# A change to a kernel

A Trainium2 kernel in Tile. Each change is traced through the code before it is run; then its result is given, and at the end why.

## The reference

~~~python
import numpy as np
import jax
import jax.numpy as jnp
def _softmax(x, axis=-1):
    return jax.nn.softmax(x, axis=axis)
def _gelu(x):
    return jax.nn.gelu(x, approximate=True)
def _silu(x):
    return jax.nn.silu(x)
def _sigmoid(x):
    return jax.nn.sigmoid(x)
def _layernorm(x, axis=-1, eps=1e-05):
    m = jnp.mean(x, axis=axis, keepdims=True)
    v = jnp.var(x, axis=axis, keepdims=True)
    return (x - m) / jnp.sqrt(v + eps)
def _scatter_add(tgt, idx, src, axis=0):
    return tgt.at[idx].add(src)
def _segment_sum(src, seg, n):
    return jax.ops.segment_sum(src, seg, n)
kernel_name = 'mk_gnn_preln_d1_gnn_r8_5a7bb6'
def setup_inputs(seed: int=0):
    np.random.seed(seed)
    _w = jnp.asarray
    def _rec_inputs():
        import jax
        import jax.numpy as jnp
        _gk = jax.random.key(seed)
        x = 0.0001712 + 1 * jax.random.normal(jax.random.fold_in(_gk, 1), (12500, 16), jnp.float32)
        src = jax.random.randint(jax.random.fold_in(_gk, 2), (400000,), 0, 12500, jnp.int32)
        dst = jax.random.randint(jax.random.fold_in(_gk, 3), (400000,), 0, 12500, jnp.int32)
        _o = jnp.argsort(dst, stable=True)
        src = src[_o]
        dst = dst[_o]
        edge_attr_8 = 0.000714719 + 1.00021 * jax.random.normal(jax.random.fold_in(_gk, 11), (400000, 8), jnp.float32)
        return (x, src, dst, edge_attr_8)
    x, src, dst, edge_attr_8 = _rec_inputs()
    def _L0_gnn_setup():
        import jax, jax.numpy as jnp
        import numpy as np
        N_NODES = 6250
        N_EDGES = 50000
        D = 16
        E_FEAT = 8
        N_LAYERS = 3
        BN_EPS = 1e-05
        def _nnconv(x, src, dst, edge_attr, ew, eb, rw, rb):
            W = (edge_attr @ ew + eb).reshape(edge_attr.shape[0], x.shape[1], rw.shape[1])
            xj = x[src]
            msg = jnp.einsum('ei,eio->eo', xj, W)
            agg = jax.ops.segment_sum(msg, dst, num_segments=x.shape[0])
            return agg + x @ rw + rb
        def _batchnorm(x, gamma, beta):
            mean = jnp.mean(x, axis=0)
            var = jnp.mean(jnp.square(x - mean), axis=0)
            return (x - mean) * jax.lax.rsqrt(var + BN_EPS) * gamma + beta
        key = jax.random.key(seed)
        ks = jax.random.split(key, 12)
        x = jax.random.normal(ks[0], (N_NODES, D), dtype=jnp.float32)
        edge_index = jax.random.randint(ks[1], (2, N_EDGES), 0, N_NODES, dtype=jnp.int64)
        edge_attr = jax.random.normal(ks[2], (N_EDGES, E_FEAT), dtype=jnp.float32)
        s = 0.1
        edge_w = jax.random.normal(ks[3], (N_LAYERS, E_FEAT, D * D), dtype=jnp.float32) * s
        edge_b = jax.random.normal(ks[4], (N_LAYERS, D * D), dtype=jnp.float32) * s
        root_w = jax.random.normal(ks[5], (N_LAYERS, D, D), dtype=jnp.float32) * s
        root_b = jax.random.normal(ks[6], (N_LAYERS, D), dtype=jnp.float32) * s
        bn_gamma = jnp.ones((N_LAYERS - 1, D), dtype=jnp.float32)
        bn_beta = jnp.zeros((N_LAYERS - 1, D), dtype=jnp.float32)
        pred_w = jax.random.normal(ks[7], (D, D), dtype=jnp.float32) * s
        pred_b = jax.random.normal(ks[8], (D,), dtype=jnp.float32) * s
        return {'x': x, 'edge_index': edge_index, 'edge_attr': edge_attr, 'edge_w': edge_w, 'edge_b': edge_b, 'root_w': root_w, 'root_b': root_b, 'bn_gamma': bn_gamma, 'bn_beta': bn_beta, 'pred_w': pred_w, 'pred_b': pred_b}
    _L0_gnn_all = _L0_gnn_setup()
    _L0_gnn_in = {k: v for k, v in _L0_gnn_all.items() if k in ('edge_w', 'edge_b', 'root_w', 'root_b', 'bn_gamma', 'bn_beta', 'pred_w', 'pred_b')}
    del _L0_gnn_all
    return {'x': x, 'src': src, 'dst': dst, 'edge_attr_8': edge_attr_8, 'L0_gnn_edge_w': _L0_gnn_in['edge_w'], 'L0_gnn_edge_b': _L0_gnn_in['edge_b'], 'L0_gnn_root_w': _L0_gnn_in['root_w'], 'L0_gnn_root_b': _L0_gnn_in['root_b'], 'L0_gnn_bn_gamma': _L0_gnn_in['bn_gamma'], 'L0_gnn_bn_beta': _L0_gnn_in['bn_beta'], 'L0_gnn_pred_w': _L0_gnn_in['pred_w'], 'L0_gnn_pred_b': _L0_gnn_in['pred_b']}
def reference(x, src, dst, edge_attr_8, L0_gnn_edge_w, L0_gnn_edge_b, L0_gnn_root_w, L0_gnn_root_b, L0_gnn_bn_gamma, L0_gnn_bn_beta, L0_gnn_pred_w, L0_gnn_pred_b):
    import jax
    import jax.numpy as jnp
    def _L0_gnn_ref(x, edge_index, edge_attr, edge_w, edge_b, root_w, root_b, bn_gamma, bn_beta, pred_w, pred_b):
        import jax, jax.numpy as jnp
        import numpy as np
        N_NODES = 6250
        N_EDGES = 50000
        D = 16
        E_FEAT = 8
        N_LAYERS = 3
        BN_EPS = 1e-05
        def _nnconv(x, src, dst, edge_attr, ew, eb, rw, rb):
            W = (edge_attr @ ew + eb).reshape(edge_attr.shape[0], x.shape[1], rw.shape[1])
            xj = x[src]
            msg = jnp.einsum('ei,eio->eo', xj, W)
            agg = jax.ops.segment_sum(msg, dst, num_segments=x.shape[0])
            return agg + x @ rw + rb
        def _batchnorm(x, gamma, beta):
            mean = jnp.mean(x, axis=0)
            var = jnp.mean(jnp.square(x - mean), axis=0)
            return (x - mean) * jax.lax.rsqrt(var + BN_EPS) * gamma + beta
        src, dst = (edge_index[0], edge_index[1])
        h = x
        for i in range(N_LAYERS - 1):
            h = _nnconv(h, src, dst, edge_attr, edge_w[i], edge_b[i], root_w[i], root_b[i])
            h = _batchnorm(h, bn_gamma[i], bn_beta[i])
            h = jax.nn.relu(h)
        h = _nnconv(h, src, dst, edge_attr, edge_w[-1], edge_b[-1], root_w[-1], root_b[-1])
        h = jax.nn.relu(h)
        return h @ pred_w + pred_b
    edge_index = jnp.stack([src, dst])
    h = jnp.maximum(_layernorm(x, axis=-1), 0.0)
    x = x + _L0_gnn_ref(h, edge_index, edge_attr_8, L0_gnn_edge_w, L0_gnn_edge_b, L0_gnn_root_w, L0_gnn_root_b, L0_gnn_bn_gamma, L0_gnn_bn_beta, L0_gnn_pred_w, L0_gnn_pred_b)
    return x
_drawn_inputs = setup_inputs
def setup_inputs(seed=0):
    import zlib
    import numpy as np
    out = dict(_drawn_inputs(seed))
    spreads = {'L0_gnn_bn_gamma': (1.0, 0.2), 'L0_gnn_bn_beta': (0.0, 0.1)}
    factors = {'L0_gnn_root_b': 7.314}
    for name, (base, spread) in spreads.items():
        noise = np.random.default_rng([zlib.crc32(name.encode()), seed]).standard_normal(out[name].shape)
        drawn = base * np.exp(spread * noise) if base else spread * noise
        out[name] = jnp.asarray(drawn.astype(out[name].dtype))
    for name, factor in factors.items():
        out[name] = (out[name] * factor).astype(out[name].dtype)
    return out
~~~

## The kernel

This version passes the check below. Parts that the changes do not touch are left out, as marked.

~~~python
from contextlib import ExitStack
import concourse.bass as bass
import concourse.tile as tile
from concourse import mybir
from concourse.bass import ds
from concourse.masks import make_identity
from concourse._compat import with_exitstack
FP = mybir.dt.float32
BF = mybir.dt.bfloat16
F16 = mybir.dt.float16
FR = mybir.dt.float32r
F8 = mybir.dt.float8e4
# ... lines 13 to 15 left out
AX = mybir.AxisListType
DVE = mybir.EngineType.DVE
PSUM = bass.MemoryType.PSUM
DRAM = bass.MemoryType.DRAM
P = 128
TU = 14
W = 64
BP = 125
CB = 4
RB = 25
Q = 4
QC = 4
ROOT = 32
QB = 3
NBKT = 33
BP2 = 17
NT = NBKT + 1
NH = 17
BH, BL = 4, 9
REC = 28
PG_STEP = 7
FINE = (0, 2)
SPREAD = 24
# ... lines 39 to 45 stand in the diff
@with_exitstack
def kernel_body(
    ctx: ExitStack,
    tc: tile.TileContext,
    x: bass.AP,
# ... lines 51 to 62 left out
):
    nc = tc.nc
    N, D = x.shape
    E, F = edge_attr.shape
    L = edge_w.shape[0]
    FD = F * D
    NC = N // BP
    NB = NC // CB
    EPS = 1e-5
    PQ = P // Q
    CQ = NC // Q
    STEPS = [(c, min(QC, CQ - c)) for c in range(0, CQ, QC)]
    UE = P * TU
    NBU = 2 * GROUPS
# ... lines 77 to 79 left out
    NU = NBU + NPU + (1 if TAIL else 0)
    assert N == BP * CB * NB and FD == P and NC == QB * NBKT + 1
    assert E == E0 + NPU * UE + TAIL * P and 4 * BH * W <= 1024
    const = ctx.enter_context(tc.tile_pool(name="const", bufs=1))
    dram = ctx.enter_context(tc.tile_pool(name="dram", bufs=1, space=DRAM))
    ident = const.tile([P, P], FP, name="ident")
    make_identity(nc, ident)
    def iota(name, shape, pattern, dtype, base=0, mult=0):
# ... lines 88 to 102 left out
    hx = const.tile([ROOT + D, N + W], FP, name="hx")
    hT = hx[:D]
    nodes = hx[:, :N].rearrange("d (p c) -> d p c", c=NC)
    h3 = const.tile([BP, NC, 3, D], BF, name="h3")
# ... lines 107 to 111 left out
    miscs = const.tile([P, GROUPS], I32, name="miscs")
    ctrl = const.tile([P, 2 * NU + 4], I32, name="ctrl")
    base_of, more_of, turns_of = 0, NU, 2 * NU
    ew = const.tile([FD, L, D], FP, name="ew")
    eb = const.tile([D, L, D], FP, name="eb")
    whole_w = const.tile([ROOT + D, L, PQ], FP, name="whole_w")
    gamma = const.tile([P, L - 1], FP, name="gamma")
    beta = const.tile([P, L - 1], FP, name="beta")
    alike = const.tile([P, Q, PQ], FP, name="alike")
    pw = const.tile([P, Q, D], FP, name="pw")
    pb = const.tile([P, D], FP, name="pb")
    tables = [dram.tile([N, D], FP, name=f"table{i}") for i in range(L)]
    halves = [(0, NH, NH), (NH, NT, NT - NH - 1)]
    sel_d = [[dram.tile([BP, QB, n, P], F8, name=f"sel{g}_{k}")
              for k, (_, _, n) in enumerate(halves)] for g in range(GROUPS)]
    seg_d = [dram.tile([P, NT, W], BF, name=f"seg{g}") for g in range(GROUPS)]
    attr_d = [dram.tile([P, NT, F], FP, name=f"attr{g}") for g in range(GROUPS)]
    spread = [g >= GROUPS - SPREAD for g in range(GROUPS)]
    SLOTS = W * NT
    spread_d = [[dram.tile([SLOTS + 1, ROW], FP, name=f"spread{g}_{s}") for s in range(2)]
                if spread[g] else None for g in range(GROUPS)]
    zeros_d = dram.tile([SLOTS, ROW], FP, name="zeros")
    v_d = [dram.tile([NBKT, P], F16, name=f"v{g}") for g in range(GROUPS)]
    x_rows = x.rearrange("(p c) d -> p c d", c=NC)
    out_rows = out.rearrange("(p c) d -> p c d", c=NC)
# ... lines 137 to 147 left out
    def to_root(pool, ps, layer, b):
        rows = pool.tile([BP, CB, D], FP, name="root_rows", bufs=2)
        nc.sync.dma_start(rows, tables[layer].rearrange("(p c) d -> p c d", c=NC)[
            :, b * CB:(b + 1) * CB, :])
        pr = ps.tile([ROOT + D, CB, BP], FP, name="pr", tag="pt", bufs=2)
        for j in range(CB):
            nc.tensor.matmul(pr[ROOT:, j, :], rows[:, j, :], ident[:BP, :BP], start=True,
# ... lines 155 to 157 left out
    def split(rows, rest, c0, c1):
        r = rows[:, c0:c1, :]
        rest = rest[:, c0:c1, :]
        nc.scalar.copy(h3[:, c0:c1, 0, :], r)
        nc.vector.tensor_sub(rest, r, h3[:, c0:c1, 0, :])
        nc.scalar.copy(h3[:, c0:c1, 1, :], rest)
        nc.vector.tensor_sub(h3[:, c0:c1, 2, :], rest, h3[:, c0:c1, 1, :])
    def row_blocks():
        return [slice(c, c + RB) for c in range(0, NC, RB)]
    def write_table(rows, layer, cs):
        nc.sync.dma_start(tables[layer].rearrange("(p c) d -> p c d", c=NC)[:, cs, :],
                          rows[:, cs, :])
# ... lines 170 to 173 left out
    nc.gpsimd.memset(beta, 0.0)
    nc.gpsimd.memset(pw, 0.0)
    nc.scalar.copy(whole_w[:D, :, :D], ident[:D, :D].unsqueeze(1).to_broadcast([D, L, D]))
    with tc.tile_pool(name="first", bufs=1) as first, \
            tc.tile_pool(name="psf", bufs=2, space=PSUM) as psf:
        dsts = first.tile([P, NU, TU], I32, name="dsts")
        whole = NBU + NPU
        cut = whole // 2
        nc.sync.dma_start(dsts[:, :cut, :], dst_u[:, :cut, :])
        nc.scalar.dma_start(dsts[:, cut:whole, :], dst_u[:, cut:, :])
        if TAIL:
            nc.sync.dma_start(dsts[:, whole, :TAIL], dst_tail)
        xt = first.tile([BP, NC, D], FP, name="xt")
# ... lines 187 to 191 left out
        with nc.allow_non_contiguous_dma(reason="small weights"):
# ... lines 193 to 196 left out
            for j in range(Q):
                at = slice(j * PQ, j * PQ + D)
                nc.scalar.dma_start(gamma[at], bn_gamma.rearrange("l o -> o l"))
                nc.scalar.dma_start(beta[at], bn_beta.rearrange("l o -> o l"))
                nc.scalar.dma_start(pw[at, j], pred_w)
            nc.scalar.dma_start(pb, pred_b.rearrange("(a o) -> a o", a=1).broadcast_to([P, D]))
        zeros = first.tile([W, NT * ROW], FP, name="zeros_s")
# ... lines 204 to 206 left out
        nc.vector.memset(alike, 0.0)
        for j in range(Q):
            nc.vector.tensor_add(alike, alike, ident[:, j * PQ:(j + 1) * PQ].unsqueeze(
                1).to_broadcast([P, Q, PQ]))
        nc.gpsimd.affine_select(out=above, in_=ones, pattern=[[1, P]], base=0,
                                channel_multiplier=-1, compare_op=ALU.is_gt, fill=0.0)
        nc.vector.scalar_tensor_tensor(tri, ident, -4096.0, above, ALU.mult, ALU.add)
        to = first.tile([P, NU, TU], FP, name="to")
        nc.vector.tensor_copy(to[:, :whole, :], dsts[:, :whole, :])
# ... lines 216 to 248 left out
        stat = first.tile([BP, NC], FP, name="stat")
        rstd = first.tile([BP, NC], FP, name="rstd")
        sq = first.tile([BP, NC, D], FP, name="sq")
# ... lines 252 to 269 left out
    class Sort:
# ... lines 271 to 275 left out
        def start(self):
            pool, us, g = self.pool, self.us, self.g
            ext, bkt, _, _ = self.nums
# ... lines 279 to 317 left out
        def ranks(self, s):
# ... lines 319 to 334 left out
            pm = self.ps.tile([P, 2, TU + 1], FP, name="pm", tag="pt", bufs=2)
# ... lines 336 to 341 left out
        def places(self):
            pool, us, rank = self.pool, self.us, self.rank
            _, _, row, col = self.nums
            flat = [P, 2, TU]
            over, pm = self.over, self.pm
            bad = badu[:, 2 * self.g:2 * self.g + 2]
            nc.vector.tensor_scalar(bad, pm[:, :, TU], float(W), BAD, ALU.is_gt, ALU.mult)
            if self.spread:
# ... lines 350 to 354 left out
                far = pool.tile(flat, FP, name="far", bufs=2)
# ... lines 356 to 368 left out
            far = pool.tile(flat, FP, name="far", bufs=2)
# ... lines 370 to 391 left out
        def scatter(self):
            def one(s, t):
# ... lines 394 to 398 left out
        def pick(self, half):
            pool = self.pool
            flat = slice(half, 2 * TU, 2)
# ... lines 402 to 408 left out
            rec = self.rec[:, flat].rearrange("p t (b c) -> p t b c", c=2)
            for b in range(BL):
                nc.vector.tensor_tensor(
                    pd[:, :, b], self.dig[:, flat, b].unsqueeze(2).to_broadcast(shape), rec,
                    ALU.mult)
            self.ops = getattr(self, "ops", []) + [(oh, pd)]
        def move(self, half):
            pool = self.pool
            if half == 0:
                self.moved = self.ps.tile([P, 2, 512], FP, name="moved")
# ... lines 419 to 436 left out
        def keep(self):
# ... lines 438 to 454 left out
            nc.vector.scalar_tensor_tensor(v, blk, float(P), lo, ALU.mult, ALU.add)
            nc.vector.tensor_sub(v, v, firsts[:, :NT])
            nc.vector.scalar_tensor_tensor(miscs[:, g:g + 1], lo[:, NBKT:], float(NC),
                                           blk[:, NBKT:], ALU.mult, ALU.add)
            pv = self.ps.tile([NBKT, P], FP, name="pv", tag="pt", bufs=2)
# ... lines 460 to 465 left out
            for t0, t1, _ in halves:
# ... lines 467 to 472 left out
        def selectors(self, k):
            pool, g = self.pool, self.g
            t0, _, n = halves[k]
            vb = pool.tile([BP, n, P], F16, name="vb", tag="vb", bufs=1)
            nc.sync.dma_start(
                vb.rearrange("p t s -> p (t s)"),
                v_d[g][t0:t0 + n, :].rearrange("t s -> (t s)").rearrange(
                    "(a n) -> a n", a=1).broadcast_to([BP, n * P]))
            for q in range(QB):
                sel = pool.tile([BP, n, P], BF, name="sel_k", tag="sel_k", bufs=2)
                nc.vector.tensor_scalar(sel, vb, lanes[:BP, q:q + 1], None, ALU.is_equal)
                sel8 = pool.tile([BP, n, P], F8, name="sel8", tag="sel8", bufs=2)
                nc.scalar.activation(sel8, sel, AF.Copy, saturate=False)
                nc.sync.dma_start(sel_d[g][k][:, q], sel8)
    def numbers(pool, g0, g1):
        n = (g1 - g0) * 2
        shape = [P, n, TU]
# ... lines 490 to 502 left out
        floor_over(lo, s, tmp, NC)
        nc.vector.scalar_tensor_tensor(blk, lo, -float(NC), s, ALU.mult, ALU.add)
        floor_over(bkt, blk, tmp, QB)
        floor_over(s, bkt, tmp, BL)
        nc.vector.scalar_tensor_tensor(col, s, -float(BL), bkt, ALU.mult, ALU.add)
        nc.vector.tensor_scalar(row, s, float(W), 4096.0, ALU.mult, ALU.add)
        units = slice(2 * g0, 2 * g1)
        nc.vector.scalar_tensor_tensor(
            bkt, wide[:, units].unsqueeze(2).to_broadcast(shape), BAD, bkt, ALU.mult, ALU.add)
# ... lines 512 to 515 left out
    def outer(z, attr, feats):
        T = z.shape[1]
        nc.vector.tensor_mul(
            z[:, :, :F, :],
            attr.unsqueeze(3).to_broadcast([P, T, F, D]),
            feats.unsqueeze(2).to_broadcast([P, T, F, D]),
        )
    class Layer:
        def __init__(self, layer, pool, ps, first):
            self.layer, self.pool, self.ps, self.first = layer, pool, ps, first
            self.later = []
        def new(self):
            return self.ps.tile([P, 2, FD + D], FP, name="sums", bufs=1 if self.first else 3)
        def pt(self, shape, name):
            return self.ps.tile(shape, FP, name=name, tag="pt", bufs=2)
        def add(self, sums, at_of, n, parts=1):
            layer, pool = self.layer, self.pool
            s = pool.tile([P, FD + D], FP, name="s", bufs=2)
            st = pool.tile([P, 2, P], FP, name="st", bufs=2)
            nc.scalar.copy(s[:n], sums[:n, 0])
            if parts == 2:
                nc.vector.tensor_add(s[:n], s[:n], sums[:n, 1])
            def turn():
                pt = self.pt([P, 2, P], "pst")
                nc.tensor.transpose(pt[:, 0, :n], s[:n, :FD], ident[:n, :n])
                nc.tensor.transpose(pt[:D, 1, :n], s[:n, FD:], ident[:n, :n])
                nc.scalar.copy(st[:, 0, :n], pt[:, 0, :n])
                nc.scalar.copy(st[:D, 1, :n], pt[:D, 1, :n])
            def put():
                po = self.pt([D, P], "po")
                nc.tensor.matmul(po[:, :n], ew[:, layer, :], st[:, 0, :n], start=True, stop=False)
                nc.tensor.matmul(po[:, :n], eb[:, layer, :], st[:D, 1, :n], start=False,
                                 stop=True)
                for k, at in enumerate(at_of()):
                    window = hT[:, ds(at, W)]
                    nc.vector.tensor_add(window, window, po[:, k * W:(k + 1) * W])
            return [turn, put]
        def bases(self, u, n):
            _, values = nc.values_load_multi_w_load_instructions(
                ctrl[0:1, base_of + u:base_of + u + n], engines=[DVE], min_val=0, max_val=N - 1,
                skip_runtime_bounds_check_because=IN_RANGE)
            return values
        def gather(self, z, idx):
            nc.gpsimd.indirect_dma_start(
                out=z, out_offset=None, in_=tables[self.layer],
                in_offset=bass.IndirectOffsetOnAxis(ap=idx, axis=0))
    class Selected:
        def __init__(self, lay, g, j, mates):
            self.lay, self.g, self.j, self.mates = lay, g, j, mates
# ... lines 565 to 569 left out
            self.fine = not lay.first and j in FINE
        def load(self):
            lay, g, pool = self.lay, self.g, self.lay.pool
            if self.j == 0:
                self.mates["attr"] = pool.tile([P, NT, F], FP, name="attr", bufs=2)
                nc.sync.dma_start(self.mates["attr"], attr_d[g])
            a, b = self.a - self.t0, self.b - self.t0
            n = min(self.b, NBKT) - self.a
            self.sel = pool.tile([BP, QB, n, P], F8, name="sel", tag="sel", bufs=2 if lay.first else 3)
# ... lines 579 to 587 stand in the diff
            self.px = lay.ps.tile([P, nt, 3, D], FP, name="px", bufs=2 if lay.first else 3)
            for t in range(nt):
                for q in range(QB):
                    nc.tensor.matmul(
                        self.px[:, t].rearrange("p s d -> p (s d)"),
# ... lines 593 to 595 left out
        def multiply(self):
            nt = self.px.shape[1]
            self.z = z = self.lay.pool.tile([P, nt, F + 1, D], FP, name="z", tag="z",
                                            bufs=3 if self.lay.first else 5)
            nc.vector.tensor_reduce(z[:, :, F, :], self.px.rearrange("p t s d -> p t d s"),
                                    AX.X, ALU.add)
            outer(z, self.mates["attr"][:, self.a:self.a + nt, :], z[:, :, F])
            if self.b == NT:
                far = self.mates["far"]
                outer(far, self.mates["attr"][:, NBKT:, :], far[:, :, F])
            if self.fine:
                self.z2 = self.lay.pool.tile([P, self.b - self.a, 2, FD + D], FR, name="z2",
                                             tag="z2", bufs=2)
                nc.scalar.copy(self.z2[:, :, 0, :], z.rearrange("p t f d -> p t (f d)"))
        def refine(self):
            self.seg = self.lay.masks[self.fine].pop(0)
            self.lay.masks[self.fine].append(self.seg)
            for s in range(2):
                rows = slice(s * W, (s + 1) * W)
                nc.scalar.copy(self.seg[rows, :self.b - self.a, s], self.segb[rows])
            if self.fine:
                nc.vector.tensor_sub(self.z2[:, :, 1, :],
                                     self.z.rearrange("p t f d -> p t (f d)"),
                                     self.z2[:, :, 0, :])
        def scatter(self):
            lay = self.lay
            if self.j == 0:
                self.mates["sums"] = lay.new()
            sums = self.mates["sums"]
            for t in range(self.a, self.b):
                if self.fine:
                    to, z = sums, self.z2[:, t - self.a]
                else:
                    to, z = sums[:, 0], self.z[:, t - self.a] if t < NBKT else (
                        self.mates["far"][:, 0])
                nc.tensor.matmul(to, self.seg[:, t - self.a].rearrange("p s w -> p (s w)"),
# ... lines 632 to 635 left out
            return lay.add(sums, lambda: lay.bases(2 * self.g, 2), P,
                           2 if FINE and not lay.first else 1)
    class Gathered:
        def __init__(self, lay, us, t0, mates):
            self.lay, self.us, self.t0, self.mates = lay, us, t0, mates
            self.sizes = [TU if u < NPU else TAIL for u in us]
            self.last = t0 + PG_STEP >= TU
# ... lines 643 to 648 stand in the diff
                self.mates["ea"] = []
                for u in self.us:
                    ea = pool.tile([P, TU * F], FP, name="ea", bufs=3 if self.lay.first else 6)
                    if u < NPU:
                        nc.sync.dma_start(ea, ea_u[:, NBU + u, :])
                    else:
                        nc.sync.dma_start(ea[:, :TAIL * F], ea_tail)
                    self.mates["ea"].append(ea.rearrange("p (t f) -> p t f", f=F))
            self.x, self.z = [], []
            for k, u in enumerate(self.us):
                T = min(self.t0 + PG_STEP, self.sizes[k]) - self.t0
# ... lines 660 to 666 stand in the diff
                self.x.append(xg)
        def select(self):
            pass
        def refine(self):
            pass
        def multiply(self):
            while self.gathers:
                self.gathers.pop(0)()
            self.seg = []
            for k, u in enumerate(self.us):
                xg = self.x[k]
                if xg is None:
                    self.z.append(None)
                    self.seg.append(None)
                    continue
                T = xg.shape[1]
                z = self.lay.pool.tile([P, T, F + 1, D], FP, name="zg", tag="zg",
                                       bufs=3 if self.lay.first else 4)
                self.z.append(z)
                outer(z, self.mates["ea"][k][:, self.t0:self.t0 + T, :], xg)
                nc.scalar.copy(z[:, :, F, :], xg)
                seg = self.lay.pool.tile([P, T, W], FP, name="seg", tag="segg", bufs=2 if self.lay.first else 4)
                c = u * TU + self.t0
                nc.vector.tensor_tensor(
                    seg, win.unsqueeze(1).to_broadcast([P, T, W]),
                    rel[:, c:c + T].unsqueeze(2).to_broadcast([P, T, W]), ALU.is_equal)
                self.seg.append(seg)
        def scatter(self):
            lay = self.lay
            if self.t0 == 0:
                self.mates["sums"] = lay.new()
            sums = self.mates["sums"]
# ... lines 699 to 707 left out
            if not self.last:
                return []
            n = len(self.us)
            return lay.add(sums, lambda: lay.bases(NBU + self.us[0], n), n * W)
    def further(lay, u0, count, which, T, e0, w0):
        pool = lay.pool
        width = P * T
        cut = slice(e0, e0 + count * width)
        s_v = src[cut].rearrange("(u p t) -> u p t", p=P, t=T)
        d_v = dst[cut].rearrange("(u p t) -> u p t", p=P, t=T)
        e_v = edge_attr[cut, :].rearrange("(u p t) f -> u p (t f)", p=P, t=T)
        turns = nc.values_load(ctrl[0:1, turns_of + which:turns_of + which + 1], min_val=0,
                               max_val=count, skip_runtime_bounds_check_because=IN_RANGE)
        with tc.For_i(0, turns) as g:
            more = nc.values_load(ctrl[0:1, ds(g + (more_of + u0), 1)], min_val=0,
                                  max_val=(N - 1) // W + 1,
                                  skip_runtime_bounds_check_because=IN_RANGE)
            base = nc.values_load(ctrl[0:1, ds(g + (base_of + u0), 1)], engines=[DVE],
                                  min_val=0, max_val=N - 1,
                                  skip_runtime_bounds_check_because=IN_RANGE)
            idx = pool.tile([P, T], I32, name="idx", tag="idx")
            nc.sync.dma_start(idx, s_v[ds(g, 1)].rearrange("u p t -> (u p) t"))
            far_i = pool.tile([P, T], I32, name="far_i", tag="far_i")
            nc.sync.dma_start(far_i, d_v[ds(g, 1)].rearrange("u p t -> (u p) t"))
            ea = pool.tile([P, T * F], FP, name="ea_f", tag="ea_f")
            nc.sync.dma_start(ea, e_v[ds(g, 1)].rearrange("u p t -> (u p) t"))
            ea = ea.rearrange("p (t f) -> p t f", f=F)
            far = pool.tile([P, T], FP, name="far", tag="far")
            nc.vector.tensor_copy(far, far_i)
            first_of = pool.tile([P, 1], FP, name="first_of", tag="first_of")
            nc.vector.tensor_scalar_add(first_of, base1[:, ds(g + u0, 1)], float(w0 * W) + 1.0)
            nc.vector.tensor_sub(far, far, first_of.to_broadcast([P, T]))
            z = pool.tile([P, T, F + 1, D], FP, name="z_f", tag="z_f")
            for j in range(T):
                lay.gather(z[:, j, F, :], idx[:, j:j + 1])
            outer(z, ea, z[:, :, F])
            with tc.For_i(0, more) as w:
                seg = pool.tile([P, T, W], FP, name="seg_f", tag="seg_f")
                nc.vector.tensor_tensor(
                    seg, win.unsqueeze(1).to_broadcast([P, T, W]),
                    far.unsqueeze(2).to_broadcast([P, T, W]), ALU.is_equal)
                sums = lay.new()
                for j in range(T):
                    nc.tensor.matmul(sums[:W, 0], seg[:, j, :],
                                     z[:, j].rearrange("p f d -> p (f d)"),
                                     start=(j == 0), stop=(j == T - 1))
                at = base + w * W + w0 * W
                for step in lay.add(sums, lambda: [at.with_bounds(min_val=0, max_val=N - 1)], W):
                    step()
                nc.vector.tensor_scalar_add(far, far, -float(W))
    def turns(pool):
# ... lines 759 to 764 left out
        nc.vector.tensor_reduce(t[:, 0:1], badu, AX.X, ALU.max)
        nc.vector.tensor_reduce(t[:, 1:2], wide[:, NBU:NBU + NPU], AX.X, ALU.max)
        nc.vector.tensor_copy(t[:, 2:3], wide[:, NU - 1:])
        nc.vector.tensor_reduce(t[:, 3:], t[:, :3], AX.X, ALU.max)
        nc.vector.tensor_single_scalar(t, t, 0.0, ALU.is_gt)
        nc.vector.tensor_scalar_mul(t[:, 0:1], t[:, 0:1], float(NBU))
# ... lines 771 to 780 stand in the diff
                                             name=f"mask{fine}{i}", bufs=1)
                                   for i in range(2)]
                for t in lay.masks[fine]:
                    for s in range(2):
                        nc.gpsimd.memset(t[(1 - s) * W:(2 - s) * W, :, s].bitcast(FP), 0.0)
            ways = [list(range(GROUPS - SPREAD)), list(range(GROUPS - SPREAD, GROUPS))]
            order = []
            for i in range(GROUPS):
                order.append(ways[(i + 1) * SPREAD // GROUPS > i * SPREAD // GROUPS].pop(0))
            items, fetches, starts = [], [], []
            steps = []
            for us in pairs:
                mates = {}
                steps += [(us, t0, mates) for t0 in range(0, TU, PG_STEP)]
            for i, g in enumerate(order):
                mates = {}
# ... lines 797 to 804 stand in the diff
                            fetches.append(items[-1])
            later = []
            gathers, scatters = [], []
            rates = [1.1 * (NU - NBU) * TU / len(items), 1.1 * SPREAD * 2 * TU / len(items)]
            due = [0.0, 0.0]
            def some_dmas():
                for k in range(2):
                    due[k] = min(due[k] + rates[k], 2 * rates[k])
                while max(due) >= 1:
                    for k, lists in enumerate((gathers, scatters)):
                        if due[k] < 1:
                            continue
                        due[k] -= 1
                        lists[:] = [q for q in lists if q]
                        if lists:
# ... lines 820 to 834 stand in the diff
                        items[i + 2].multiply()
                    if 0 <= i + 1 < n:
                        items[i + 1].refine()
                    todo = [q.pop(0) for q in later]
                    later[:] = [q for q in later if q]
                    if 0 <= i < n:
                        more = items[i].scatter()
                        if more:
                            later.append(more)
                        if isinstance(items[i], Gathered) and fetched < len(fetches):
                            fetches[fetched].fetch()
                            gathers.append(fetches[fetched].gathers)
                            fetched += 1
                    for step in todo:
                        step()
                    some_dmas()
                    if layer == 0 and 8 <= i < 8 + NB:
                        to_root(pool, ps, layer, i - 8)
                    if layer and 8 <= i < 8 + len(roots):
                        roots[i - 8]()
# ... lines 855 to 863 stand in the diff
                            return
                        g = order[i]
                        if way is not None and spread[g] != way:
                            return
                        if what == "start":
                            if spread[g] not in nums or g >= nums[spread[g]][0] + CHUNK:
                                nums[spread[g]] = numbers(
                                    sort, g, min(g + CHUNK, GROUPS if spread[g] else
                                                 GROUPS - SPREAD))
                            sorts[g] = Sort(sort, ps, g, nums[spread[g]])
                        if what == "keep":
                            while sorts[g].scatters:
                                sorts[g].scatters.pop(0)()
                        getattr(sorts[g], what)(*args)
                        if what == "scatter":
                            scatters.append(sorts[g].scatters)
# ... lines 880 to 887 left out
                    def quarter(k):
                        for what, lead, *args in plan:
                            if (k + lead) % 4 == 0:
                                stage(what, (k + lead) // 4, *args)
                    for k in range(-31, 0):
                        quarter(k)
                        some_dmas()
                    at = {k + j: 4 * i + j for i, k in enumerate(starts) for j in range(4)}
# ... lines 896 to 902 stand in the diff
            lay = Layer(layer, pool, ps, False)
            some = nc.values_load(ctrl[0:1, turns_of + 3:turns_of + 4], min_val=0, max_val=1,
                                  skip_runtime_bounds_check_because=IN_RANGE)
            with tc.For_i(0, some):
                further(lay, 0, NBU, 0, TU, 0, 0)
# ... lines 908 to 910 left out
    def whole(ps, layer):
        parts = []
        for c0, n in STEPS:
            act = ps.tile([P, 512], FP, name=f"act{c0}")
            for j in range(Q):
                at = j * CQ + c0
                nc.tensor.matmul(act[j * PQ:(j + 1) * PQ, :n * BP], whole_w[:, layer, :],
                                 nodes[:, :, at:at + n].rearrange("k p c -> k c p"),
                                 start=True, stop=True, skip_group_check=True)
            parts.append(act)
# ... lines 921 to 963 stand in the diff
                    :, :, :, :D]
                r, e = (quarters(a)[:, c0:c0 + n] for a in (rows, rest))
# ... lines 966 to 974 stand in the diff
    def roots_of(feats):
        def step(j, c0, c1):
            nc.scalar.copy(
                nodes[ROOT:, :, j * CQ + c0:j * CQ + c1].rearrange("d p c -> d c p"),
                feats[j * PQ:j * PQ + D, c0:c1])
        return [lambda j=j, c0=c0: step(j, c0, min(c0 + 2 * QC, CQ))
                for c0 in range(0, CQ, 2 * QC) for j in range(Q)]
    def predict():
        with tc.tile_pool(name="last", bufs=1) as last, \
                tc.tile_pool(name="psl", bufs=1, space=PSUM) as ps:
            rows = last.tile([BP, NC, D], FP, name="rows")
            nc.sync.dma_start(rows, x_rows)
            nc.vector.tensor_add(rows, rows, pb[:BP, :].unsqueeze(1).to_broadcast([BP, NC, D]))
            feats = last.tile([P, CQ, BP], FP, name="feats")
            acts = whole(ps, L - 1)
            for k, (c0, n) in enumerate(STEPS):
                f = feats[:, c0:c0 + n, :]
                nc.scalar.activation(f.rearrange("p c n -> p (c n)"), acts[k][:, :n * BP],
                                     AF.Relu)
                for c in range(n):
                    nc.tensor.matmul(acts[k][:BP, c * Q * D:(c + 1) * Q * D], f[:, c, :],
                                     pw.rearrange("p j d -> p (j d)"), start=True, stop=True,
                                     skip_group_check=True)
# ... lines 998 to 1012 stand in the diff
def kernel(**inputs):
    import numpy as np
    import concourse.bacc as bacc
    from concourse.bass_utils import run_bass_kernel_spmd
    nc = bacc.Bacc("TRN2", target_bir_lowering=False, num_devices=1)
    arrays, args = {}, []
    for name in _INS:
        a = np.ascontiguousarray(inputs[name])
        arrays[f"in_{name}"] = a
        args.append(nc.dram_tensor(f"in_{name}", a.shape, mybir.dt.from_np(a.dtype),
                                   kind="ExternalInput").ap())
    shape = arrays["in_x"].shape
    args.append(nc.dram_tensor("out_x", shape, FP, kind="ExternalOutput").ap())
# ... lines 1026 to 1029 left out
~~~

## The check

Each version is built for the chip and then run in the instruction-level simulator with its race detector on. The run must end, and the outputs must be finite and agree with the reference within bounds. A version can fail by a data race, a semaphore race, a deadlock, NaN or inf, wrong values, a read of memory that it has not written, or a refusal by the build. The simulator fills memory that was never written with NaN and refuses most reads of bytes that still belong to an earlier tile. Tile gives a tile its slot at its first write; tiles of one tag take their slots in the order in which the code first writes them, while other ready work may be reordered; a deadlock over slots is found when the kernel is built.

## Change 1, to the kernel above

~~~diff
--- before.py
+++ after.py
@@ -39,7 +39,8 @@
 ROW = 16
 GROUPS = 80
 CHUNK = 2
-AHEAD = 3
+AHEAD = (3, 6)
+LAG = 6
 BAD = 1.0e6
 MAGIC = 12582912.0
 IN_RANGE = "worked out from dst, whose entries are node numbers"
@@ -579,9 +580,11 @@
             nc.sync.dma_start(self.sel, sel_d[g][self.k][:, :, a:a + n, :])
             self.segb = pool.tile([P, b - a, W], BF, name="segb", tag="segb", bufs=4)
             nc.sync.dma_start(self.segb, seg_d[g][:, self.a:self.b, :])
+        def far(self):
             if self.j == 0:
-                self.mates["far"] = pool.tile([P, 1, F + 1, D], FP, name="z_far", bufs=3)
-                lay.gather(self.mates["far"][:, 0, F, :], miscs[:, g:g + 1])
+                far = self.lay.pool.tile([P, 1, F + 1, D], FP, name="z_far", bufs=3)
+                self.lay.gather(far[:, 0, F, :], miscs[:, self.g:self.g + 1])
+                self.mates["far"] = far
         def select(self):
             lay = self.lay
             nt = min(self.b, NBKT) - self.a
@@ -643,6 +646,8 @@
             self.gathers = []
         def load(self):
             pass
+        def far(self):
+            pass
         def fetch(self):
             pool = self.lay.pool
             if self.t0 == 0:
@@ -660,7 +665,7 @@
                 if T <= 0:
                     self.x.append(None)
                     continue
-                xg = pool.tile([P, T, D], FP, name="xg", tag="xg", bufs=2 * AHEAD + 2)
+                xg = pool.tile([P, T, D], FP, name="xg", tag="xg", bufs=2 * AHEAD[not self.lay.first] + 2)
                 self.gathers += [
                     lambda xg=xg, j=j, c=u * TU + self.t0 + j: self.lay.gather(
                         xg[:, j, :], srcs[:, c:c + 1]) for j in range(T)]
@@ -771,10 +776,9 @@
         nc.vector.tensor_scalar_mul(t[:, 1:2], t[:, 1:2], float(NPU))
         nc.vector.tensor_copy(ctrl[:, turns_of:], t)
     pairs = [list(range(NU - NBU))[i:i + 2] for i in range(0, NU - NBU, 2)]
-    def layer_sum(layer, roots=()):
-        with tc.tile_pool(name=f"l{layer}", bufs=2) as pool, \
-                tc.tile_pool(name=f"ps{layer}", bufs=1, space=PSUM) as ps:
-            lay = Layer(layer, pool, ps, layer == 0)
+    def layer_sum(layer):
+        with tc.tile_pool(name=f"l{layer}", bufs=2) as pool:
+            lay = Layer(layer, pool, None, layer == 0)
             lay.masks = {}
             for fine in [False] if layer == 0 else [False, True]:
                 lay.masks[fine] = [pool.tile([P, (NH + 1) // 2, 2, W], FR if fine else FP,
@@ -797,8 +801,9 @@
                 starts.append(len(items))
                 for j in range(4):
                     items.append(Selected(lay, g, j, mates))
-                    done = i * 4 + j + 1 if layer else (i + 1) * (j == 3) * 4
-                    while len(fetches) < done * len(steps) // (4 * GROUPS):
+                    done = i * 4 + j + 1 - LAG if layer else (i + 1) * (j == 3) * 4
+                    last = 4 * GROUPS - (LAG if layer else 0)
+                    while len(fetches) < done * len(steps) // last:
                         n = 1 if layer else 2
                         for step in steps[len(fetches):len(fetches) + n]:
                             items.append(Gathered(lay, *step))
@@ -820,15 +825,26 @@
                             lists[0].pop(0)()
                         if k == 1 and len(lists) > 1:
                             lists.append(lists.pop(0))
-            def flow(between):
-                for f in fetches[:AHEAD]:
-                    f.fetch()
-                    gathers.append(f.gathers)
-                fetched = AHEAD
+            ahead, started = AHEAD[layer > 0], 4
+            for item in items[:started]:
+                item.load()
+            for f in fetches[:ahead]:
+                f.fetch()
+                gathers.append(f.gathers)
+            roots = []
+            if layer:
+                feats = pool.tile([P, CQ, BP], FP, name="feats", bufs=1)
+                normalise(layer - 1, feats, pool)
+                roots = roots_of(feats)
+            def flow(ps, between):
+                lay.ps = ps
+                fetched = ahead
                 n = len(items)
                 for i in range(-4, n + 3):
                     if 0 <= i + 4 < n:
-                        items[i + 4].load()
+                        if i + 4 >= started:
+                            items[i + 4].load()
+                        items[i + 4].far()
                     if 0 <= i + 3 < n:
                         items[i + 3].select()
                     if 0 <= i + 2 < n:
@@ -855,9 +871,11 @@
                     between(i)
                 assert not later
             if layer:
-                flow(lambda i: None)
+                with tc.tile_pool(name=f"ps{layer}", bufs=1, space=PSUM) as ps:
+                    flow(ps, lambda i: None)
             else:
-                with tc.tile_pool(name="sort", bufs=1) as sort:
+                with tc.tile_pool(name="sort", bufs=1) as sort, \
+                        tc.tile_pool(name=f"ps{layer}", bufs=1, space=PSUM) as ps:
                     sorts, nums = {}, {}
                     def stage(what, i, way=None, *args):
                         if not 0 <= i < GROUPS:
@@ -896,7 +914,7 @@
                     def between(i):
                         if i in at:
                             quarter(at[i])
-                    flow(between)
+                    flow(ps, between)
                     turns(sort)
         with tc.tile_pool(name=f"f{layer}", bufs=1) as pool, \
                 tc.tile_pool(name=f"psf{layer}", bufs=1, space=PSUM) as ps:
@@ -921,43 +939,54 @@
         return parts
     def quarters(a):
         return a.rearrange("p (j c) d -> p c j d", j=Q)
-    def normalise(layer, feats):
-        with tc.tile_pool(name=f"n{layer}", bufs=1) as npool, \
-                tc.tile_pool(name=f"psn{layer}", bufs=1, space=PSUM) as ps:
-            rows = npool.tile([BP, NC, D], FP, name="rows")
-            rest = npool.tile([BP, NC, D], FP, name="rest")
-            stat = npool.tile([P, 2, len(STEPS)], FP, name="stat")
+    def normalise(layer, feats, pool):
+        with tc.tile_pool(name=f"psn{layer}", bufs=1, space=PSUM) as ps:
+            rows = pool.tile([BP, NC, D], FP, name="rows", tag="z2", bufs=2)
+            rest = pool.tile([BP, NC, D], FP, name="rest", tag="z2", bufs=2)
+            n_steps = len(STEPS)
+            stat = pool.tile([P, 2, n_steps], FP, name="stat", bufs=1)
             acts = whole(ps, layer)
-            def total(k, by, name):
-                one = npool.tile([P, 1], FP, name=name + "_one")
-                nc.vector.tensor_reduce(one, stat[:, k], AX.X, ALU.add)
-                pm = ps.tile([P, 1], FP, name="pm")
-                nc.tensor.matmul(pm, alike.rearrange("p j d -> p (j d)"), one, start=True,
-                                 stop=True)
-                mean = npool.tile([P, 1], FP, name=name)
-                nc.vector.tensor_scalar_mul(mean, pm, by)
-                return mean
-            for k, (_, n) in enumerate(STEPS):
-                nc.vector.tensor_reduce(stat[:, 0, k:k + 1], acts[k][:, :n * BP], AX.X, ALU.add)
             for k in range(0, N, SLOTS):
                 m = min(SLOTS, N - k)
                 nc.sync.dma_start(hT[:, k:k + m], zeros_d.rearrange("s r -> (s r)").rearrange(
                     "(r s) -> r s", r=ROW)[:, :m])
-            less = total(0, -1.0 / N, "less")
+            def mean_of(parts, nodes_in, name):
+                n = parts.shape[1]
+                pm = ps.tile([P, 2], FP, name="pm")
+                nc.tensor.matmul(pm[:, :n], alike.rearrange("p j d -> p (j d)"), parts, start=True,
+                                 stop=True)
+                mean = pool.tile([P, n], FP, name=name, bufs=1)
+                nc.vector.tensor_scalar_mul(mean, pm[:, :n], 1.0 / nodes_in)
+                return mean
+            cut = STEPS[0][1] * BP
+            nc.vector.tensor_reduce(stat[:, 0, 0:1], acts[0][:, :cut], AX.X, ALU.add)
+            shift = mean_of(stat[:, 0, 0:1], -float(Q * cut), "shift")
             for k, (_, n) in enumerate(STEPS):
-                sq = npool.tile([P, QC * BP], FP, name="sq", bufs=2)
-                nc.scalar.activation(sq[:, :n * BP], acts[k][:, :n * BP], AF.Square, bias=less,
-                                     accum_out=stat[:, 1, k:k + 1])
-            scale = total(1, 1.0 / N, "scale")
-            nc.vector.tensor_scalar_add(scale, scale, EPS)
+                far = pool.tile([P, QC * BP], FP, name="far", tag="zg", bufs=4)[:, :n * BP]
+                nc.vector.tensor_scalar(far, acts[k][:, :n * BP], shift, 0.0, ALU.add, ALU.add,
+                                        accum_out=stat[:, 0, k:k + 1])
+                sq = pool.tile([P, QC * BP], FP, name="sq", tag="zg", bufs=4)[:, :n * BP]
+                nc.scalar.activation(sq, far, AF.Square, accum_out=stat[:, 1, k:k + 1])
+            both = pool.tile([P, 2], FP, name="both", bufs=1)
+            nc.vector.tensor_reduce(both, stat, AX.X, ALU.add)
+            mean = mean_of(both, N, "mean")
+            scale = pool.tile([P, 1], FP, name="scale", bufs=1)
+            nc.vector.tensor_mul(scale, mean[:, 0:1], mean[:, 0:1])
+            nc.vector.scalar_tensor_tensor(scale, mean[:, 1:2], EPS, scale, ALU.add, ALU.subtract)
             nc.scalar.activation(scale, scale, AF.Sqrt)
+            less = pool.tile([P, 1], FP, name="less", bufs=1)
+            nc.vector.tensor_sub(less, shift, mean[:, 0:1])
             nc.vector.reciprocal(scale, scale)
             nc.vector.tensor_mul(scale, scale, gamma[:, layer:layer + 1])
             for k, (c0, n) in enumerate(STEPS):
                 f = feats[:, c0:c0 + n, :]
                 flat = f.rearrange("p c n -> p (c n)")
                 nc.vector.tensor_scalar(flat, acts[k][:, :n * BP], less, scale, ALU.add, ALU.mult)
-                nc.scalar.activation(flat, flat, AF.Relu, bias=beta[:, layer:layer + 1])
+                if k % 2:
+                    nc.vector.tensor_scalar(flat, flat, beta[:, layer:layer + 1], 0.0, ALU.add,
+                                            ALU.max)
+                else:
+                    nc.scalar.activation(flat, flat, AF.Relu, bias=beta[:, layer:layer + 1])
                 for c in range(n):
                     nc.tensor.transpose(acts[k][:BP, c * P:(c + 1) * P], f[:, c, :], ident)
                 got = acts[k][:BP, :n * P].rearrange("p (c j d) -> p c j d", j=Q, d=PQ)[
@@ -966,9 +995,9 @@
                 parts = [quarters(h3[:, :, s, :])[:, c0:c0 + n] for s in range(3)]
                 nc.scalar.copy(parts[0], got)
                 nc.vector.tensor_copy(r, got)
-                quarter = tables[layer + 1].rearrange("(p j c) d -> p c j d", c=CQ, j=Q)
-                for c in range(n):
-                    nc.sync.dma_start(quarter[:, c0 + c], r[:, c])
+                to, frm = (a.rearrange("p (j c) d -> p j (c d)", j=Q)[:, :, c0 * D:(c0 + n) * D]
+                           for a in (tables[layer + 1].rearrange("(p c) d -> p c d", c=NC), rows))
+                nc.sync.dma_start(to, frm)
                 nc.vector.tensor_sub(e, r, parts[0])
                 nc.scalar.copy(parts[1], e)
                 nc.vector.tensor_sub(parts[2], e, parts[1])
@@ -998,15 +1027,11 @@
                 r = quarters(rows)[:, c0:c0 + n]
                 nc.vector.tensor_add(r, r, acts[k][:BP, :n * Q * D].rearrange(
                     "p (c j d) -> p c j d", j=Q, d=D))
-                quarter = out.rearrange("(p j c) d -> p c j d", c=CQ, j=Q)
-                for c in range(n):
-                    nc.sync.dma_start(quarter[:, c0 + c], r[:, c])
-    layer_sum(0)
-    for layer in range(1, L):
-        with tc.tile_pool(name=f"h{layer}", bufs=1) as hpool:
-            feats = hpool.tile([P, CQ, BP], FP, name="feats")
-            normalise(layer - 1, feats)
-            layer_sum(layer, roots_of(feats))
+                to, frm = (a.rearrange("p (j c) d -> p j (c d)", j=Q)[:, :, c0 * D:(c0 + n) * D]
+                           for a in (out_rows, rows))
+                nc.sync.dma_start(to, frm)
+    for layer in range(L):
+        layer_sum(layer)
     predict()
 _INS = ['x', 'src', 'dst', 'edge_attr_8', 'L0_gnn_edge_w', 'L0_gnn_edge_b', 'L0_gnn_root_w',
         'L0_gnn_root_b', 'L0_gnn_bn_gamma', 'L0_gnn_bn_beta', 'L0_gnn_pred_w', 'L0_gnn_pred_b']
~~~

### Trace

1. The hunks, in order.
 - Constants: `AHEAD` becomes `(3, 6)`, and `LAG = 6` is new.
 - `Selected.load`: the `z_far` tile and its gather move into a new `far()`; `Gathered.far` is empty.
 - `xg`: `bufs` goes from 8 to 8 (first layer) or 14 (later layers).
 - `layer_sum`: loses `roots`; `Layer` gets `None` for `ps`; only the SBUF pool opens at the top.
 - Fetch placement: `done` and the divisor take `LAG` for later layers.
 - Prologue: `items[:4]` loads and the first `ahead` fetches move out of `flow`, ahead of `normalise` and of the PSUM pools. `flow` takes `ps`, skips `load()` below 4 and calls `far()`.
 - The call sites open `ps{layer}` just before `flow`.
 - `normalise`: uses the layer pool (tags `z2`, `zg`), shifted one-pass statistics, Relu split over two engines, and one table DMA per step.
 - `predict`: one output DMA per step. The driver loop shrinks.

2. Space and tags in `normalise`. `rows` and `rest` are 100 × 16 × 4 = 6400 B each on tag `z2` with `bufs=2`. The pool's `z2` tile is `[P, b - a, 2, 144]` float32r, at 9 columns 10368 B, so both fit in its slots. `far` and `sq` are 500 × 4 = 2000 B under `zg`, whose own tile is 7 × 9 × 16 × 4 = 4032 B. The extra `xg` buffers add 6 × 448 = 2688 B. `feats` (12500 B) only changes pool. The growth is small.

3. PSUM in `normalise`. `STEPS` runs over range(0, 25, 4), seven entries, so `act0`..`act24` take seven banks and `pm` takes one: eight, the whole of PSUM. `psn` closes before `ps{layer}` opens. `Layer` holds `None` meanwhile; is `lay.ps` touched early? `load` and `fetch` use only `pool` in their printed lines, and `flow` sets `lay.ps = ps` first. That closes.

4. Statistics. `cut` = 4 × 125 = 500; `mean_of(..., -float(Q * cut))` divides by −2000, so `shift` is minus the mean over the first step's nodes in all four quarters. `far` = act + shift with a summing accumulator; `sq` squares it with its own accumulator. `both` reduces over seven steps to `[P, 2]`, and `pm` has two columns. Then `scale` = (E[d²] + EPS) − E[d]², and `less` = shift − E[d], giving act − mean. The signs agree. The seven columns of `stat` are each written before `both` reads them. Column 0 of `stat[:, 0]` is rewritten after the shift's matmul read it, an ordinary write after read that Tile orders.

5. Relu split: for odd `k`, the Vector engine takes add `beta`, max 0.0. Both forms give relu(f + beta). Operands are SBUF, one tensor and one `[P, 1]` scalar; legal.

6. Table write: `to` is `"p (j c) d -> p j (c d)"` sliced `c0*D:(c0+n)*D`, and `frm` the same view of `rows`. For c0 = 4, n = 4 that is elements 64..127 of each quarter, partition first: the same nodes as the old per-column writes. The last step, c0 = 24, n = 1, covers 384..399. The `predict` store has the same shape.

7. Fetch pacing in later layers. `done` = 4i + j + 1 − 6 is −5 at first, so nothing is added; the last item gives 320 − 6 = 314 = `last`, so all steps are added. Six steps ahead is three pairs, hence six `ea` tiles against `bufs` 6. After step 0 scatters, step 6 wants `ea` slots that step 1 still reads. Does that close a cycle? Step 1's `multiply` needs only its own `ea` and `xg`, already fetched, and other ready work may pass the waiting DMA. No cycle shows.

8. Is the gather from `tables[layer]` still behind `normalise`? `fetch` only appends lambdas to `self.gathers`; they run in `some_dmas` or `multiply`, inside `flow`. `far()` also runs in `flow`. So for layers 1 and 2 the table writes are traced first, and `items[:4].load()` touches only `sel_d`, `seg_d` and `attr_d`, filled during layer 0. That hoist is safe for those layers.

9. The same prologue in layer 0. The line is `ahead, started = AHEAD[layer > 0], 4`, then `for item in items[:started]: item.load()`, with no test of `layer`. The layer-0 items begin with four `Selected` of `order[0]`: `done` is `(i + 1) * (j == 3) * 4`, zero until j = 3, and `items.append(Selected...)` precedes the fetch loop. So `items[0..3]` are j = 0..3 of the first group.

10. What these loads read: `attr_d[g]`, `sel_d[g][self.k][:, :, a:a + n, :]`, `seg_d[g][:, self.a:self.b, :]`. Who writes them? `selectors` issues `nc.sync.dma_start(sel_d[g][k][:, q], sel8)`, a method of `Sort`. `Sort` objects are made only in `stage("start", ...)`, reached from `quarter(k)` in `for k in range(-31, 0)`, inside the `with tc.tile_pool(name="sort", ...)` block after the prologue. The writers of `seg_d` and `attr_d` are not among the printed lines, but `sel_d` alone decides.

11. Could the old order have been the same? Before, every load sat in `flow`, at `i = -4` onwards, and `flow(between)` was called after the 31 leading quarters. Those sorted the first group before its load. Now `if i + 4 >= started` skips the in-flow load for indices 0..3, so the early one is the only one.

12. Does Tile reorder it? Dependencies follow traced order: a read traced before a write becomes a write-after-read, so the load goes first and `selectors` waits for it. Nothing in the printed lines writes `sel_d[order[0]]` earlier; it is a fresh `dram.tile`. The first trip therefore fetches DRAM bytes nobody has written, for all four quarters of the first group, and matmuls would then take NaN selectors.

13. Weighing. Steps 2 to 8 leave no other fault. The layer-0 prologue load is certain on every schedule and is met before any arithmetic. It should show as a read of never-written memory, in the simulator; NaN further on would be its consequence. The forecast is failure by that read.

Verdict before the run: it reads memory that it has not written, or goes out of bounds (chance of passing: 4 in 100).

### Result

The version produced NaN or inf.

~~~text
NonfiniteError: attr0_343 has 34816 nan elements, 100%
~~~

## Trying a fix

Steps 9 to 12 found it. `attr0_343` is `attr_d[0]`: `order[0]` is 0, and 128 × 34 × 8 = 34816, so the whole table was unwritten. Layer 0 needs its loads back behind the leading quarters; later layers can keep them in the prologue, ahead of `normalise`.

~~~diff
--- before.py
+++ after.py
@@ -826,5 +826,5 @@
                         if k == 1 and len(lists) > 1:
                             lists.append(lists.pop(0))
-            ahead, started = AHEAD[layer > 0], 4
+            ahead, started = AHEAD[layer > 0], 4 if layer else 0
             for item in items[:started]:
                 item.load()
~~~

With `started` 0 in layer 0, the prologue loads nothing and `flow` loads `items[0]` at i = -4, after the 31 leading quarters, as the passing version did. Layers 1 and 2 keep four early loads from tables filled in layer 0. No tile or byte is added. The remaining risk is a fault hidden by the stop in layer 0: the shared `z2` and `zg` slots, the shifted statistics or the merged table writes. Recounted, these hold, so a pass is likely. Chance of passing: 85 in 100.

The patched version passed the check.

The run confirms that layer 0 must not load ahead of its sort, and that the rest of the change passes with it; the patched version was not run on a chip. The patch cures the fault and gives up only layer 0's load hoist. "The prologue loads nothing" is too wide: `fetches[:ahead]` still loads `ea` tiles there. "Filled in layer 0" rests partly on left-out writers of `attr_d` and `seg_d`.

## Why change 1 failed

Tile takes dependencies in traced order, so a load traced ahead of a fresh tile's first writer makes the writer wait and reads unwritten bytes. Before the change, the loads stood in `flow`, after the `range(-31, 0)` quarters. A chip would be harmed (not run): the code makes it sum group 0 from whatever bytes DRAM held.

The trace in hindsight. The forecast was right about the cause: steps 9 to 12 decide it, and the patched version bears them out. The result is named NaN or inf, where step 13 and the verdict named a read of unwritten memory; the message finds the NaN in the unwritten DRAM tile itself. Step 13's "before any arithmetic" is unsupported: the arithmetic of the `first` block is traced before `layer_sum(0)`.

Step 8 is false in "`fetch` only appends lambdas": it also issues `nc.sync.dma_start(ea, ea_u[:, NBU + u, :])` or the tail load, which is harmless here. Its "inside `flow`" holds for layers 1 and 2 only: in layer 0 `some_dmas()` also runs after each of the leading quarters. Step 1's "just before `flow`" is false for layer 0, where `ps{layer}` opens with the `sort` pool, ahead of those quarters. Step 7's "needs only its own `ea` and `xg`" is too narrow: `multiply` also takes `zg` and `segg` slots, and the patched version was built without a deadlock. Step 9 is false in "with no test of `layer`": the quoted line holds `layer > 0`; only `started` lacks the test.

Step 10 argued from `sel_d`, while the message names `attr0`, whose writer is left out; the result settles that it too was unwritten. Step 8's "filled during layer 0" and step 11's "sorted the first group before its load" rest partly on left-out lines, and the patched version supports both.

To carry over. When a prefetch is hoisted out of a loop shared by several layers, check for each layer, the first above all, that the code writing the fetched DRAM tiles is traced before the new place.
